# A change to a kernel

A Trainium2 kernel in raw Bass. Each change is traced through the code before it is run; then its result is given, and at the end why.

## The inputs

From the reference program:

~~~python
kernel_name = 'mk_flamingo_gated_d2_seqx_r4_4f5c08'
~~~

The reference program's inputs, by name, type and shape:

~~~text
x: float32 [8, 100, 256]
ctx_1024: float32 [8, 361, 256]
g_xattn: float32 [2]
g_ffn: float32 [2]
L0_xattn_w_ref: float32 [256, 512]
L0_xattn_b_ref: float32 [512]
L0_xattn_w_attn: float32 [256, 768]
L0_xattn_b_attn: float32 [768]
L0_xattn_w_proj: float32 [256, 256]
L0_xattn_b_proj: float32 [256]
L0_ffn_clip_x: float32 [1]
L0_ffn_clip_down: float32 [1]
L0_ffn_w_gate: float32 [704, 256]
L0_ffn_w_up: float32 [704, 256]
L0_ffn_w_down: float32 [256, 704]
L1_xattn_w_q: float32 [256, 256]
L1_xattn_b_q: float32 [256]
L1_xattn_w_k: float32 [256, 256]
L1_xattn_b_k: float32 [256]
L1_xattn_w_v: float32 [256, 256]
L1_xattn_b_v: float32 [256]
L1_xattn_w_o: float32 [256, 256]
L1_xattn_b_o: float32 [256]
L1_ffn_gate_w: float32 [256, 8]
L1_ffn_gate_b: float32 [8]
L1_ffn_w1: float32 [8, 256, 1024]
L1_ffn_b1: float32 [8, 1024]
L1_ffn_w2: float32 [8, 1024, 256]
L1_ffn_b2: float32 [8, 256]
~~~

## The kernel

This version passes the check below. Parts that the changes do not touch are left out, as marked.

~~~python
from contextlib import ExitStack
import concourse.bass as bass
from concourse import mybir
ALU = mybir.AluOpType
ACT = mybir.ActivationFunctionType
F32 = mybir.dt.float32
F16 = mybir.dt.float16
X = mybir.AxisListType.X
XY = mybir.AxisListType.XY
P = 128
WS = 16.0
MAGIC = 12582912.0
EPS = 1e-5
QMAX = 127.0
BIG = 32768.0
def flamingo(nc, x, ctx_seq, g_xattn, g_ffn,
# ... lines 17 to 20 left out
    B, T, D = x.shape
    TC = ctx_seq.shape[1]
    NT = B * T
    H = 16
    DH = D // H
    KC = D // P
    NTILE = -(-NT // P)
# ... lines 28 to 30 left out
    NI = w_gate.shape[0]
    NIB = -(-NI // P)
    LASTI = NI - (NIB - 1) * P
    E = w1.shape[0]
    DF = w1.shape[2]
    FC = DF // P
    CH = -(-TC // 3)
    CSZ = [CH, (TC - CH) // 2, (TC - CH) // 2]
    COFF = [0, CSZ[0], CSZ[0] + CSZ[1]]
    KROWS = 4 * DH
# ... lines 41 to 45 left out
    GW = HG * VW
# ... lines 47 to 56 left out
    with top:
        def sb(name, shape, dt=F32, es=top):
            return es.enter_context(nc.sbuf_tensor(name, shape, dt))
        def sem(name):
            return top.enter_context(nc.semaphore(name))
        PS = top.enter_context(nc.psum_tensor("PS", [P, 8, 512], F32))
# ... lines 63 to 66 left out
        misc = [PS[:, 5, :], PS[:, 6, :], PS[:, 7, :]]
        xr = sb("xr", [P, NTILE, D])
        xn = sb("xn", [P, NTILE, D])
        xTh = sb("xTh", [P, KC, NT], F16)
        xTl = sb("xTl", [P, KC, NT], F16)
        ident = sb("ident", [P, P])
# ... lines 73 to 79 left out
        tg = sb("tg", [P, 4])
# ... lines 81 to 85 left out
        bpr = sb("bpr", [P, 2, D])
# ... lines 87 to 98 left out
        magic = sb("magic", [P, 2])
# ... lines 100 to 110 left out
        s_dve = sem("vector_step")
# ... lines 112 to 116 left out
        s_wd = sem("wide_product_done")
        s_wh = sem("wide_high_half_done")
        s_wf = sem("wide_tile_freed")
# ... lines 120 to 122 left out
        s_mf = sem("misc_bank_freed")
# ... lines 124 to 135 left out
        s_nm = [sem(f"max_row_loaded{p}") for p in range(2)]
# ... lines 137 to 161 left out
        def pool_rstd(pool, k):
            pool.wait_ge(s_var, k + 1)
            nc.gpsimd.tensor_tensor(rstd[:, :], veps[:, :], mhalf[:, :], ALU.pow).then_inc(s_rstd, 1)
        def transpose_rows(pe, n, kc, k=None):
            for t, (t0, tn) in enumerate(TT):
                if k is not None:
                    pe.wait_ge(s_xn, k * NTILE + t + 1)
                last = nc.tensor.transpose(wide[n % 4][:, t0:t0 + tn], xn[0:tn, t, kc * P:(kc + 1) * P],
                                           ident[0:tn, 0:tn])
            last.then_inc(s_wd, 1)
        def project_T(pe, n, wh, wl, mb):
# ... lines 173 to 177 left out
            last.then_inc(s_wd, 1)
        def wide_hi(act, n, dst, bias=None):
            act.wait_ge(s_wd, n + 1)
            src = wide[n % 4][:, 0:NT]
            if bias is None:
                nc.scalar.activation(dst, src, ACT.Copy).then_inc(s_wh, 1)
            else:
                nc.scalar.activation(dst, src, ACT.Identity, bias=bias).then_inc(s_wh, 1)
        def wide_lo(dve, n, hi, dst, bias=None, nh=None):
            dve.wait_ge(s_wh, (n if nh is None else nh) + 1)
            src = wide[n % 4][:, 0:NT]
            if bias is None:
                nc.vector.tensor_tensor(dst, src, hi, ALU.subtract).then_inc(s_wf, 1)
            else:
# ... lines 192 to 197 stand in the diff
        KSa = sb("KS", [P, 2, H, S0], F16, es_att)
        KS = [KSa[0:KROWS + 1, p] for p in range(2)]
        QS = [sb(f"QS{p}", [KROWS + 1, H, T], F16, es_att) for p in range(2)]
        PT = sb("PT", [P, 4, H, T], F32, es_att)
        qh = sb("qh", [P, KC, NT], F16, es_att)
        ql = sb("ql", [P, KC, NT], F16, es_att)
        aallw = sb("aall", [P, B, D], F32, es_att)
        aall = aallw[0:T]
        mx = [sb(f"mx{p}", [T, H], F32, es_att) for p in range(2)]
        nm = [sb(f"nm{p}", [H, T], F16, es_att) for p in range(2)]
# ... lines 208 to 218 stand in the diff
        Vs = sb("Vs", [T, B, H, VW], F32, es_a)
        wah = sb("wah", [P, KC, 3 * D], F16, es_a)
        wal = sb("wal", [P, KC, 3 * D], F16, es_a)
        wrh = sb("wrh", [P, KC, D], F16, es_a)
        wrl = sb("wrl", [P, KC, D], F16, es_a)
# ... lines 224 to 310 left out
        def pe_PV(pe, j, o, h, layer, stn, mkn, nrn):
# ... lines 312 to 325 left out
            dst = pv_bank[0:GW, g * T:(g + 1) * T]
# ... lines 327 to 346 left out
        def act_hi_K(act, j, o, k, n):
# ... lines 348 to 351 left out
            nc.scalar.activation(kc_[l][p][:, 0, mb, :], misc[MBANK[UK + k]][:, 0:TC], ACT.Identity,
                                 bias=bcol[:, 2 + l, mb:mb + 1]).then_inc(s_mh, 1)
        def act_exp(act, j, o, t, layer, stn):
# ... lines 355 to 358 left out
            if layer == 0:
                kn, bias = (T, 0.0) if c == 0 else (CSZ[c - 1], ctxb[0:CSZ[c - 1], 0:1])
            else:
                kn, bias = CSZ[c], 0.0
# ... lines 363 to 412 left out
        def sp_ctx(sp, j, o):
            p = o % 2
            b = 2 * j + o
            src = ctx_seq[bass.ds(b, 1), :, :].rearrange("a t d -> (a t) d")
# ... lines 417 to 429 left out
        def sp_stack_in(sp, j, o, mb, dst, dram, own):
# ... lines 431 to 433 left out
            if own:
                src = dram[hs, :, :, bass.ds(b * T, T)].rearrange("h d s t -> (d s) h t")
            else:
                src = dram[bass.ds(b, 1), hs].rearrange("b h d s t -> (d s) (b h) t")
# ... lines 438 to 443 left out
        def sp_stack1(sp, j, o, mb, keys=True, queries=True):
# ... lines 445 to 449 left out
        with nc.Block() as block:
            @block.sync
            def _(sp):
# ... lines 453 to 493 left out
                def round0(j, u, ctx, keys, nxt):
# ... lines 495 to 501 left out
                    if ctx:
                        sp.wait_ge(s_mf, n0 + 2)
                        sp_ctx(sp, j, u + 4)
                    if keys:
                        sp.wait_ge(s_mf, n0 + 4)
                        sp_keys_out(sp, j, u + 2, 0)
                        sp.wait_ge(s_mf, n0 + 6)
# ... lines 509 to 511 left out
                    if nxt:
                        sp.wait_ge(s_mf, n1 + 1)
                        sp.dma_start(QS[1 - p][KROWS:KROWS + 1, :, :], nm[1 - p][:, :]).then_inc(s_nm[1 - p], 16)
# ... lines 515 to 517 left out
                    if nxt:
                        sp.wait_ge(s_mf, n1 + 4)
                        sp.dma_start(v1_dram[bass.ds(2 * j + u + 1, 1)].rearrange("b p n -> (b p) n"),
                                     V1s[1 - p][:, :, :, :].rearrange("p c h v -> p (c h v)")).then_inc(s_v1w[1 - p], 16)
                with sp.Fori(0, B // 2 - 2) as j:
                    for u in range(2):
# ... lines 524 to 533 stand in the diff
                nc.gpsimd.memset(xr[:, FULL, :], 0.0).then_inc(s_pad, 1)
                nc.gpsimd.memset(ident[:, :], 0.0)
                nc.gpsimd.memset(krow[:, :], WS * WS)
# ... lines 537 to 542 left out
                nc.gpsimd.memset(magic[:, 1:2], -MAGIC).then_inc(s_const, 1)
                pool.wait_ge(s_const, 1)
                nc.gpsimd.affine_select(out=ident[:, :], in_=ident[:, :], compare_op=ALU.not_equal, fill=1.0,
                                        base=0, pattern=[[-1, P]], channel_multiplier=1).then_inc(s_const, 1)
                nc.gpsimd.affine_select(out=bigid[:, :], in_=bigid[:, :], compare_op=ALU.not_equal, fill=BIG,
                                        base=0, pattern=[[-1, T]], channel_multiplier=1).then_inc(s_const, 1)
                nc.gpsimd.affine_select(out=maskv[:, 0:T], in_=maskv[:, 0:T], compare_op=ALU.is_ge, fill=-BIG,
                                        base=0, pattern=[[-1, T]], channel_multiplier=1).then_inc(s_const, 1)
# ... lines 551 to 558 left out
                def masks(j, u):
                    for g in range(H // HG):
                        hs = slice(g * HG, (g + 1) * HG)
                        pool.wait_ge(s_exp, 16 * (2 * j + u) + 4 * g + 2)
                        pool.sem_inc(s_mb, 1)
                        nc.gpsimd.affine_select(out=PT[0:T, 0, hs, :], in_=PT[0:T, 0, hs, :], compare_op=ALU.is_ge,
                                                fill=0.0, base=0, pattern=[[0, HG], [1, T]], channel_multiplier=-1)
# ... lines 566 to 574 stand in the diff
                        (bcol[:, 0, :], b_attn[0:D].rearrange("(k p) -> p k", p=P)),
                        (bcol[:, 1, :], b_attn[D:2 * D].rearrange("(k p) -> p k", p=P)),
# ... lines 577 to 582 left out
                    act.dma_start(dst, src, allow_slow_non_contiguous=k <= 4).then_inc(s_bias, 16)
                act.wait_ge(s_wr[0], 16)
                nc.scalar.activation(wah[:, :, :], r_attn, ACT.Copy, scale=WS).then_inc(s_wh8, 1)
                for kc in range(KC):
                    wide_hi(act, kc, xTh[:, kc, :])
                for dst, src in (
# ... lines 589 to 594 left out
                    act.dma_start(dst, src).then_inc(s_small, 16)
# ... lines 596 to 605 left out
                nc.scalar.activation(gwh[:, :, :], gwr[:, :, :], ACT.Copy, scale=WS).then_inc(s_wh8, 1)
                nc.scalar.activation(tg[:, :], gts[:, :], ACT.Tanh)
                nc.scalar.activation(clipt[:, :], clips[:, :], ACT.Tanh, scale=0.5).then_inc(s_tanh, 1)
                for n, dsts in ((8, (w1kh[:, 0], wvh[:, :, 1])), (9, (w1kh[:, 1], wph[:, 1]))):
                    act.wait_ge(s_wd, n + 1)
# ... lines 611 to 614 left out
                for o in range(2):
                    for kc in range(KC):
                        act_hi_T(act, 0, o, kc, 6 * o + kc)
                    for k in range(4):
# ... lines 619 to 628 stand in the diff
                                act_hi_T(act, j, u + 2, k, n0 + k)
                            else:
                                act_hi_K(act, j, u + 2, k - 2, n0 + k)
                    act_evac(act, j, u, 0)
                with act.Fori(0, B // 2 - 1) as j:
# ... lines 634 to 640 stand in the diff
                for kc in range(KC):
                    transpose_rows(pe, kc, kc, 0)
# ... lines 643 to 649 left out
                for n in range(2):
# ... lines 651 to 657 left out
                    last.then_inc(s_wd, 1)
                pe.wait_ge(s_wr[2], 64)
                for n in range(2):
                    pe.wait_ge(s_wf, 8 + n - 3)
                    for i in range(2):
                        for kc in range(KC):
                            for ob in range(KC):
                                o0 = 512 * i + kc * D + ob * P
                                last = nc.tensor.transpose(wide[(8 + n) % 4][:, o0:o0 + P],
                                                           r_l1[2 * n + i][:, ob, kc * P:(kc + 1) * P], ident[:, :])
                    last.then_inc(s_wd, 1)
# ... lines 669 to 678 left out
                for h in range(H):
                    pe_SM(pe, 0, 0, h, 0, 0)
# ... lines 681 to 687 stand in the diff
                        if t == 4:
                            pe.wait_ge(s_vsb[u], 16 * (j + 1))
                        pe_ST(pe, j, u, t, 0, 0, 0)
                        if keys and t in TKS:
                            k = TKS[t]
                            if k < 2:
                                pe_T(pe, j, u + 2, k, n0 + k)
                            else:
                                pe_K(pe, j, u + 2, k - 2, n0 + k, n0 + 1)
                        if nxt:
                            for _ in range(SMH[t]):
                                pe_SM(pe, j, u + 1, h, 0, 0)
# ... lines 700 to 705 stand in the diff
                    for i in range(4):
                        pe_PV(pe, j, u, 12 + i, 0, 0, 0, 0)
                        if nxt and i == 0:
                            pe_V(pe, j, u + 1, 0, n1 + 1)
# ... lines 710 to 721 stand in the diff
                layernorm_stats(dve)
                layernorm_rows(dve, 0)
                dve.wait_ge(s_bias, 16 * 8)
                nc.vector.tensor_scalar(brow[:, :, :], brow[:, :, :], WS, None, ALU.mult)
                nc.vector.tensor_scalar(bcol[:, :, :], bcol[:, :, :], WS, None, ALU.mult).then_inc(s_biasp, 1)
                dve.wait_ge(s_wh8, 1)
                nc.vector.scalar_tensor_tensor(out=wal[:, :, :], in0=r_attn, scalar=WS, in1=wah[:, :, :],
                                               op0=ALU.mult, op1=ALU.subtract).then_inc(s_split, 1)
# ... lines 730 to 780 left out
                def round0(j, u, keys, nxt):
                    i = 2 * j + u
                    n0 = 16 + 10 * i
                    nh0 = 12 + 6 * i
                    h = 0
                    for t in range(16):
                        if keys and t in TKS:
                            k = TKS[t]
                            if k == 2 and not (isinstance(j, int) and i < 2):
                                pass
                            if k < 2:
                                dve_lo_T(dve, j, u + 2, k, n0 + k, nh0 + k)
                            else:
                                dve_lo_K(dve, j, u + 2, k - 2, n0 + k, nh0 + k)
                        if nxt:
                            for _ in range(SMH[t]):
                                dve_max(dve, j, u + 1, h, 0, 0)
                                h += 1
                        if nxt and t == NSTEP:
                            n1 = n0 + (UN if keys else 0)
                            dve_N(dve, j, u + 1, n1)
                    if nxt:
                        for c in range(3):
                            dve_V(dve, j, u + 1, c, n1 + 1 + c)
                    dve_norm(dve, j, u, 0)
                with dve.Fori(0, B // 2 - 1) as j:
# ... lines 807 to 814 stand in the diff
        U = {name: 10 + k for k, name in enumerate(PLAN)}
        HALVES = ["a0", "a1", "q_x0", "q_x1", "q0", "q1", "o_a0", "o_a1", "m_x0", "m_x1"]
        UH = {name: 8 + k for k, name in enumerate(HALVES)}
        def W(name):
            return wide[U[name] % 4]
        def pe_free(pe, name):
            pe.wait_ge(s_wf, U[name] - 3)
        def pe_attT(pe, kc, name):
            pe_free(pe, name)
            for b in range(B):
                o0 = 512 * (b // 4) + (b % 4) * T
                last = nc.tensor.transpose(W(name)[:, o0:o0 + T], aall[:, b, kc * P:(kc + 1) * P], ident[0:T, 0:T])
            last.then_inc(s_wd, 1)
        def act_attT(act, kc, name):
            act.wait_ge(s_wd, U[name] + 1)
            src = W(name).rearrange("p (a n) -> p a n", a=2)[:, :, 0:4 * T]
            nc.scalar.activation(aTh[:, kc, :].rearrange("p (a n) -> p a n", a=2), src, ACT.Copy).then_inc(s_wh, 1)
        def dve_attT(dve, kc, name):
            dve.wait_ge(s_wh, UH[name] + 1)
            src = W(name).rearrange("p (a n) -> p a n", a=2)[:, :, 0:4 * T]
            nc.vector.tensor_tensor(aTl[:, kc, :].rearrange("p (a n) -> p a n", a=2), src,
                                    aTh[:, kc, :].rearrange("p (a n) -> p a n", a=2), ALU.subtract).then_inc(s_wf, 1)
        def pe_out_proj(pe, l, names):
            for t, (t0, tn) in enumerate(TT):
                if t % 4 == 0:
                    pe_free(pe, names[t // 4])
                o0 = (t % 4) * D
                for kc in range(KC):
                    last = split3(pe, W(names[t // 4])[0:tn, o0:o0 + D], aTh[:, kc, t0:t0 + tn],
                                  aTl[:, kc, t0:t0 + tn], wph[:, l, kc, :], wpl[:, l, kc, :], kc == 0, kc == KC - 1)
                if t % 4 == 3 or t == FULL:
# ... lines 846 to 859 stand in the diff
                o0 = (t0 % 4) * D
                ins = nc.vector.scalar_tensor_tensor(
                    out=xr[0:rows, t0:t1, :], in0=W(name)[0:rows, o0:o0 + (t1 - t0) * D].rearrange(
                        "p (t d) -> p t d", d=D), scalar=scalar[0:rows, :], in1=xr[0:rows, t0:t1, :],
                    op0=ALU.mult, op1=ALU.add)
# ... lines 865 to 867 left out
                else:
                    ins.then_inc(s_dve, 1)
                    step[0] += 1
                    dve.wait_ge(s_dve, step[0])
        def pe_max_bcast(pe, nm_, nb_, k):
            pe.wait_ge(s_am, k)
            pe_free(pe, nm_)
            nc.tensor.transpose(W(nm_)[0:1, 0:P], small[:, 2:3], ident[:, :]).then_inc(s_wd, 1)
            pe.wait_ge(s_wf, U[nm_] + 1)
            nc.tensor.matmul(W(nb_)[:, 0:1], ones[0:1, :], row1[:, :], start=True, stop=True).then_inc(s_wd, 1)
        def dve_max_bcast(dve, nm_, nb_, clip, col):
            dve.wait_ge(s_wd, U[nm_] + 1)
            nc.vector.tensor_reduce(row1[:, :], W(nm_)[0:1, 0:P], X, ALU.max).then_inc(s_wf, 1)
            dve.wait_ge(s_wd, U[nb_] + 1)
            nc.vector.tensor_scalar(small[:, col:col + 1], W(nb_)[:, 0:1], clip, None, ALU.mult).then_inc(s_wf, 1)
            dve.wait_ge(s_wf, U[nb_] + 1)
            nc.vector.reciprocal(small[:, col + 1:col + 2], small[:, col:col + 1]).then_inc(s_dve, 1)
            step[0] += 1
# ... lines 886 to 899 stand in the diff
        hid = PTf[:, 0:3, :].rearrange("p c n -> p (c n)")[:, 0:NIB * NT].rearrange("p (i n) -> p i n", i=NIB)
# ... lines 901 to 909 stand in the diff
        s_hq = sem("hidden_rounded")
# ... lines 911 to 923 stand in the diff
            @block.scalar
# ... lines 925 to 939 stand in the diff
                    act.wait_ge(s_wd, U[f"gate{ib}"] + 1)
                    if ib >= 2:
                        act.wait_ge(s_wf, U[f"up{ib - 2}"] + 1)
                    nc.scalar.activation(th[ib % 2][0:n, :], W(f"gate{ib}")[0:n, 0:NT], ACT.Tanh,
                                         scale=fac[0:n, 0, ib:ib + 1]).then_inc(s_th, 1)
                for ib in range(NIB):
                    n = P if ib < NIB - 1 else LASTI
                    act.wait_ge(s_hq, ib + 1)
                    nc.scalar.activation(hq[0:n, ib, :], hid[0:n, ib, :], ACT.Identity, bias=magic[0:n, 1:2]
                                         ).then_inc(s_hz, 1)
            @block.tensor
            def _(pe):
                for kc in range(KC):
# ... lines 953 to 978 stand in the diff
                                            start=True, stop=True)
                last.then_inc(s_wd, 1)
                pe_max_bcast(pe, "xm", "xb", 1)
# ... lines 982 to 985 left out
                pe.wait_ge(s_wf, U["x1"] + 1)
                for ib in range(NIB):
                    n = P if ib < NIB - 1 else LASTI
                    for m, wt in (("gate", wgT), ("up", wuT)):
# ... lines 990 to 995 left out
                        last.then_inc(s_wd, 1)
                pe_max_bcast(pe, "hm", "hb", 2)
                pe_free(pe, "y1")
                for ib in range(NIB):
                    n = P if ib < NIB - 1 else LASTI
                    pe.wait_ge(s_hz, ib + 1)
                    for t, (t0, tn) in enumerate(TT):
# ... lines 1003 to 1006 left out
                        if ib == NIB - 1 and t in (3, FULL):
                            last.then_inc(s_wd, 1)
            @block.vector
            def _(dve):
                def link(ins):
                    ins.then_inc(s_dve, 1)
# ... lines 1013 to 1051 stand in the diff
                link(nc.vector.tensor_scalar(xn[:, :, :], xn[:, :, :], small[:, 5:6], MAGIC, ALU.mult, ALU.add))
                nc.vector.tensor_scalar(xn[:, :, :], xn[:, :, :], MAGIC + QMAX, MAGIC - QMAX - 1.0, ALU.min, ALU.max
                                        ).then_inc(s_xq, 1)
                link(nc.vector.tensor_scalar(fac[:, 0, :], wm[:, 0:NIB], small[:, 4:5], 0.5, ALU.mult, ALU.mult))
                nc.vector.tensor_scalar(fac[:, 1, :], wm[:, NIB:2 * NIB], small[:, 4:5], None, ALU.mult).then_inc(s_sc, 1)
                dve.wait_ge(s_sc, 1)
                link(nc.vector.tensor_tensor(fac[:, 2, :], fac[:, 0, :], fac[:, 1, :], ALU.mult))
                for kc in range(KC):
                    dve.wait_ge(s_wd, U[f"x{kc}"] + 1)
                    nc.vector.tensor_scalar(xTh[:, kc, :], W(f"x{kc}")[:, 0:NT], -MAGIC, None, ALU.add).then_inc(s_wf, 1)
                link(nc.vector.memset(hmx[:, :], 0.0))
                for ib in range(NIB):
# ... lines 1064 to 1069 left out
                    dve.wait_ge(s_wd, U[f"up{ib}"] + 1)
                    nc.vector.scalar_tensor_tensor(out=hid[0:n, ib, :], in0=hid[0:n, ib, :],
                                                   scalar=fac[0:n, 2, ib:ib + 1], in1=W(f"up{ib}")[0:n, 0:NT],
                                                   op0=ALU.mult, op1=ALU.mult).then_inc(s_wf, 1)
                    dve.wait_ge(s_wf, U[f"up{ib}"] + 1)
                    link(nc.vector.tensor_reduce(hmx[0:n, ib:ib + 1], hid[0:n, ib, :], X, ALU.max,
                                                 apply_absolute_value=True))
                nc.vector.tensor_reduce(small[:, 2:3], hmx[:, :], X, ALU.max).then_inc(s_am, 1)
# ... lines 1078 to 1085 left out
                for name, rows, t0, t1 in tile_groups("y0", "y1"):
                    dve.wait_ge(s_wd, U[name] + 1)
                    o0 = (t0 % 4) * D
                    ins = nc.vector.tensor_tensor(
# ... lines 1090 to 1094 left out
                    else:
                        link(ins)
                    link(nc.vector.tensor_tensor(xr[0:rows, t0:t1, :], xr[0:rows, t0:t1, :], xn[0:rows, t0:t1, :],
# ... lines 1098 to 1105 stand in the diff
        w2l = [sb(f"w2l{p}", [P, FC, D], F16, es_m) for p in range(2)]
        s_w1 = sem("expert_w1_loaded")
# ... lines 1108 to 1113 left out
        MN = 80
# ... lines 1115 to 1119 left out
        def sp_w1(sp, e):
            sp.dma_start(w1r[:, :, :], w1[bass.ds(e, 1)].rearrange("e (k p) n -> p (e k) n", p=P)).then_inc(s_w1, 16)
        def sp_w2(sp, e):
            sp.dma_start(w2r[:, :, :], w2[bass.ds(e, 1)].rearrange("e (p f) n -> p (e f) n", f=FC)).then_inc(s_w2, 16)
        def act_w1(act, e, p):
            act.wait_ge(s_w1, 16 * (e + 1))
            nc.scalar.activation(w1h[p][:, :, :, :], w1r[:, :, :].rearrange("p k (m c) -> p k c m", c=FC), ACT.Copy,
                                 scale=WS).then_inc(s_w1h, 1)
# ... lines 1128 to 1144 left out
        with nc.Block() as block:
            @block.sync
            def _(sp):
# ... lines 1148 to 1156 left out
                    sp_halves_out(sp, q_dram, (qh, ql), mb, QSLOTS, s_qw)
                sp.wait_ge(s_qw, QB + 16 * 4)
# ... lines 1159 to 1168 stand in the diff
                    if nxt:
                        sp.wait_ge(s_std, STN + NST1 * i + 6)
# ... lines 1171 to 1175 left out
                    if nxt:
                        sp.wait_ge(s_mf, MN + i + 2)
                        sp.dma_start(QS[1 - p][KROWS:KROWS + 1, :, :], nm[1 - p][:, :]).then_inc(s_nm[1 - p], 16)
# ... lines 1179 to 1186 left out
            def _(pool):
                pool_rstd(pool, 2)
            @block.scalar
            def _(act):
                for kc in range(KC):
                    wide_hi(act, U[f"q_x{kc}"], xTh[:, kc, :])
                for mb in range(KC):
                    wide_hi(act, U[f"q{mb}"], qh[:, mb, :], bcol[:, 4, mb:mb + 1])
                act_w1(act, 0, 0)
                act_w2(act, 0, 0)
                def round1(j, o, first):
                    for t in range(NST1):
                        act_exp(act, j, o, t, 1, STN)
                    act_evac(act, j, o, NBN)
                round1(0, 0, True)
                with act.Fori(0, B // 2 - 1) as j:
                    for o in (1, 2):
                        round1(j, o, False)
                round1(B // 2 - 1, 1, False)
                act_w1(act, 1, 1)
            @block.tensor
            def _(pe):
# ... lines 1209 to 1245 left out
            def _(dve):
                layernorm_stats(dve)
                layernorm_rows(dve, 2)
                for kc in range(KC):
# ... lines 1250 to 1255 stand in the diff
                dve_w1(dve, 0, 0)
                dve_w2(dve, 0, 0)
                def round1(j, o, first, nxt):
                    i = 2 * j + o
                    for h in range(H):
                        if nxt:
                            dve_max(dve, j, o + 1, h, 1, SMN)
                        if h == 1 and not first:
                            dve_norm(dve, j, o - 1, NBN)
                    if nxt:
                        dve_N(dve, j, o + 1, MN + i + 1)
                round1(0, 0, True, True)
                with dve.Fori(0, B // 2 - 1) as j:
                    for o in (1, 2):
                        round1(j, o, False, True)
                round1(B // 2 - 1, 1, False, False)
                dve_norm(dve, B // 2 - 1, 1, NBN)
                dve_w1(dve, 1, 1)
        lg = sb("lg", [P, NTILE, E])
        sc = sb("sc", [P, NTILE, E])
        rk = sb("rk", [P, NTILE, E])
        red = sb("red", [P, NTILE])
        cmp_ = sb("cmp", [P, NTILE, E, E])
# ... lines 1279 to 1285 stand in the diff
                    for k in range(2))
        af = aallw[:, :, :].rearrange("p b d -> p (b d)")
        rr = [af[:, 0:NT], af[:, NT:2 * NT], qh[:, :, :].rearrange("p k n -> p (k n)").bitcast(F32)]
# ... lines 1289 to 1301 left out
        with nc.Block() as block:
            @block.sync
            def _(sp):
                def round_w(e, first, second):
                    if first:
                        sp.wait_ge(s_w1l, e + 2)
                        sp_w1(sp, e + 2)
                    if second:
                        sp.wait_ge(s_w2l, e + 1)
                        sp_w2(sp, e + 1)
                with sp.Fori(0, E // 2 - 1) as j:
                    for u in range(2):
                        round_w(2 * j + u, True, True)
                round_w(E - 2, False, True)
                for t, (t0, tn) in enumerate(TT):
                    sp.wait_ge(s_ya, YB + NTILE * (E - 1) + t + 1)
                    sp.dma_start(of[t0:t0 + tn, :], xr[0:tn, t, :]).then_inc(s_out, 16)
                sp.wait_ge(s_out, 16 * NTILE)
            @block.gpsimd
            def _(pool):
                nc.gpsimd.memset(low[:, :, :], 1.0).then_inc(s_low, 1)
                pool.wait_ge(s_low, 1)
                nc.gpsimd.affine_select(out=low[:, :, :], in_=low[:, :, :], compare_op=ALU.is_gt, fill=0.0, base=0,
                                        pattern=[[1, E], [-1, E]], channel_multiplier=0).then_inc(s_low, 1)
                pool_rstd(pool, 3)
                def lows(j, u, n0):
                    for f in range(FC):
                        n = n0 + f
                        pool.wait_ge(s_hh, n + 1)
                        nc.gpsimd.tensor_tensor(hTl[u][:, f, :], rr[f % 3][:, :], hTh[u][:, f, :], ALU.subtract
                                                ).then_inc(s_hl, 1)
                with pool.Fori(0, E // 2) as j:
                    for u in range(2):
                        lows(j, u, FC * (2 * j + u))
            @block.scalar
            def _(act):
                for kc in range(KC):
                    act_attT(act, kc, f"o_a{kc}")
                for kc in range(KC):
                    wide_hi(act, U[f"m_x{kc}"], xTh[:, kc, :])
                act.wait_ge(s_lg, 1)
                nc.scalar.activation(sc[:, :, :], lg[:, :, :], ACT.Exp).then_inc(s_ex, 1)
                def highs(e, q):
                    for f in range(FC):
                        act.wait_ge(s_r, FC * e + f + 1)
                        nc.scalar.activation(hTh[q][:, f, :], rr[f % 3][:, :], ACT.Copy).then_inc(s_hh, 1)
                highs(0, 0)
                with act.Fori(0, E // 2 - 1) as j:
                    for u in range(2):
                        highs(2 * j + u + 1, 1 - u)
                        act_w1(act, 2 * j + u + 2, u)
                        act_w2(act, 2 * j + u + 1, 1 - u)
                highs(E - 1, 1)
                act_w2(act, E - 1, 1)
            @block.tensor
            def _(pe):
# ... lines 1358 to 1419 left out
            def _(dve):
                def link(ins):
                    ins.then_inc(s_dve, 1)
                    step[0] += 1
                    dve.wait_ge(s_dve, step[0])
# ... lines 1425 to 1434 left out
                for rows, t0, t1 in ((P, 0, FULL), (LAST, FULL, NTILE)):
                    ins = nc.vector.scalar_tensor_tensor(
# ... lines 1437 to 1516 left out
~~~

## The check

Each version is built for the chip and then run in the instruction-level simulator with its race detector on. The run must end, and the outputs must be finite and agree with the reference within bounds. A version can fail by a data race, a semaphore race, a deadlock, NaN or inf, wrong values, a read of memory that it has not written, or a refusal by the build. The simulator fills memory that was never written with NaN and refuses most reads of bytes that still belong to an earlier tile.

## Change 1, to the kernel above

~~~diff
--- before.py
+++ after.py
@@ -192,6 +192,14 @@
                 nc.vector.scalar_tensor_tensor(out=dst, in0=src, scalar=bias, in1=hi, op0=ALU.add,
                                                op1=ALU.subtract).then_inc(s_wf, 1)
         step = [0]
+        def dve_bias_in(dve, l):
+            nc.vector.tensor_scalar(bpr[:, l, :], bpr[:, l, :], tg[:, l:l + 1], None, ALU.mult).then_inc(s_dve, 1)
+            step[0] += 1
+            dve.wait_ge(s_dve, step[0])
+            nc.vector.tensor_tensor(xr[:, :, :], xr[:, :, :], bpr[:, l:l + 1, :].to_broadcast([P, NTILE, D]),
+                                    ALU.add).then_inc(s_dve, 1)
+            step[0] += 1
+            dve.wait_ge(s_dve, step[0])
         es_att = top.enter_context(ExitStack())
         bigid = sb("bigid", [T, T], F16, es_att)
         maskv = sb("maskv", [T, 2 * T], F16, es_att)
@@ -208,11 +216,29 @@
         rden = sb("rden", [T, H], F32, es_att)
         pvs = sb("pvs", [GW, H // HG * T], F32, es_att)
         Vc = [sb(f"Vc{p}", [CH, 3, H, VS], F32, es_att) for p in range(2)]
+        RD = max(NI, 2 * TC)
+        share = sb("share", [P, 2 * NIB * D + KC * RD], F32, es_att)
+        rg, ru = (share[:, m * NIB * D:(m + 1) * NIB * D].rearrange("p (i d) -> p i d", i=NIB) for m in range(2))
+        rd_ = share[:, 2 * NIB * D:].rearrange("p (k n) -> p k n", k=KC)
+        cn = [rg[0:CH, 3 * p:3 * p + 3, :] for p in range(2)]
+        kc_ = [[r[:, :, :].rearrange("p a d -> p (a d)")[:, p * 2 * TC:(p + 1) * 2 * TC].bitcast(F16).rearrange(
+            "p (s k t) -> p s k t", s=2, k=KC) for p in range(2)] for r in (ru, rd_)]
+        kfree = KSa[:, 0, :, :].rearrange("p h s -> p (h s)")
+        wgT, wuT = (kfree[:, m * KC * NI:(m + 1) * KC * NI].rearrange("p (k i) -> p k i", k=KC) for m in range(2))
+        wdT = kfree[:, 2 * KC * NI:2 * KC * NI + NIB * D].rearrange("p (i d) -> p i d", i=NIB)
+        wm = sb("wm", [P, 2 * NIB + KC], F32, es_att)
+        winv = sb("winv", [P, 2 * NIB + KC], F32, es_att)
+        WPIECES = ([(m, kc, ibs) for m in range(2) for kc in range(KC) for ibs in ((0, 1, 2, 3), (4, 5))]
+                   + [(2, 0, ibs) for ibs in ((0, 1), (2, 3), (4, 5))])
+        s_fw = sem("block_weights_loaded")
+        s_fm = sem("block_weight_maxima_taken")
+        s_fs = sem("block_weight_scales_made")
+        s_fq = sem("block_weights_rounded")
+        s_ft = sem("block_weights_turned")
+        s_fc = sem("block_weights_in_fp16")
         es_a = es_att.enter_context(ExitStack())
-        cn = [sb(f"cn{p}", [CH, 3, D], F32, es_a) for p in range(2)]
         cTh = [sb(f"cTh{p}", [P, KC, TC], F16, es_a) for p in range(2)]
         cTl = [sb(f"cTl{p}", [P, KC, TC], F16, es_a) for p in range(2)]
-        kc_ = [[sb(f"kc{l}{p}", [P, 2, KC, TC], F16, es_a) for p in range(2)] for l in range(2)]
         V1s = [xn[0:CH, :, :].rearrange("p t d -> p (t d)")[:, p * 3 * H * VW:(p + 1) * 3 * H * VW].rearrange(
             "p (c h v) -> p c h v", c=3, h=H) for p in range(2)]
         skh, skl = aTh, aTl
@@ -524,10 +550,16 @@
                         round0(j, u, True, True, True)
                 for u in range(2):
                     round0(B // 2 - 2, u, False, True, True)
-                round0(B // 2 - 1, 0, False, False, True)
                 for p in range(2):
                     for l in range(2):
                         sp.wait_ge(s_kw[l][p], KW * B // 2)
+                FI = (NIB - 1) * P
+                for dst, src in ((rg, w_gate), (ru, w_up)):
+                    sp.dma_start(dst[:, 0:NIB - 1, :], src[0:FI, :].rearrange("(i p) d -> p i d", p=P)).then_inc(s_fw, 16)
+                    sp.dma_start(dst[0:LASTI, NIB - 1, :], src[FI:NI, :]).then_inc(s_fw, 16)
+                sp.dma_start(rd_[:, :, 0:NI], w_down.rearrange("(k p) n -> p k n", p=P)).then_inc(s_fw, 16)
+                round0(B // 2 - 1, 0, False, False, True)
+                for p in range(2):
                     sp.wait_ge(s_v1w[p], 16 * B // 2)
             @block.gpsimd
             def _(pool):
@@ -566,9 +598,11 @@
                         nc.gpsimd.affine_select(out=PT[0:T, 1, hs, :], in_=PT[0:T, 1, hs, :],
                                                 compare_op=ALU.not_equal, fill=0.0, base=0,
                                                 pattern=[[0, HG], [-1, T]], channel_multiplier=1).then_inc(s_msk, 1)
-                with pool.Fori(0, B // 2) as j:
+                with pool.Fori(0, B // 2 - 1) as j:
                     for u in range(2):
                         masks(j, u)
+                masks(B // 2 - 1, 0)
+                masks(B // 2 - 1, 1)
             @block.scalar
             def _(act):
                 for k, (dst, src) in enumerate((
@@ -619,10 +653,24 @@
                         act_hi_K(act, 0, o, k, 6 * o + 2 + k)
                 act.wait_ge(s_wf, 10)
                 act.wait_ge(s_split, 2)
-                def round0(j, u, keys):
+                def rounding(k):
+                    if k == 0:
+                        act.wait_ge(s_fs, 1)
+                    if k < 2 * NIB:
+                        r, ib = (rg, ru)[k // NIB], k % NIB
+                        n = P if ib < NIB - 1 else LASTI
+                        piece = r[0:n, ib, :]
+                    else:
+                        n, piece = P, rd_[:, k - 2 * NIB, 0:NI]
+                    nc.scalar.activation(piece, piece, ACT.Identity, bias=magic[0:n, 0:1],
+                                         scale=winv[0:n, k:k + 1]).then_inc(s_fq, 1)
+                def round0(j, u, keys, weights=False):
                     n0 = 16 + 10 * (2 * j + u)
                     for t in range(16):
                         act_exp(act, j, u, t, 0, 0)
+                        if weights and 4 <= t < 4 + NIB + KC // 2:
+                            rounding(2 * (t - 4))
+                            rounding(2 * (t - 4) + 1)
                         if keys and t in TKS:
                             k = TKS[t]
                             if k < 2:
@@ -634,7 +682,7 @@
                     for u in range(2):
                         round0(j, u, True)
                 for u in range(2):
-                    round0(B // 2 - 1, u, False)
+                    round0(B // 2 - 1, u, False, u == 1)
             @block.tensor
             def _(pe):
                 pe.wait_ge(s_const, 5)
@@ -681,7 +729,22 @@
                 pe_N(pe, 0, 0, 0, 15, 15)
                 pe.wait_ge(s_kr, 32)
                 pe.wait_ge(s_mf, 16)
-                def round0(j, u, keys, nxt):
+                def turning(k):
+                    m, kc, ibs = WPIECES[k]
+                    if k >= 3:
+                        pe.wait_ge(s_fc, k - 2)
+                    pe.wait_ge(s_fq, min((m + 1) * NIB, 2 * NIB) if m < 2 else 2 * NIB + KC)
+                    for i, ib in enumerate(ibs):
+                        n = P if ib < NIB - 1 else LASTI
+                        if m < 2:
+                            last = nc.tensor.transpose(misc[k % 3][:, i * P:i * P + n],
+                                                       (rg, ru)[m][0:n, ib, kc * P:(kc + 1) * P], ident[0:n, 0:n])
+                        else:
+                            for q in range(KC):
+                                last = nc.tensor.transpose(misc[k % 3][0:n, i * D + q * P:i * D + (q + 1) * P],
+                                                           rd_[:, q, ib * P:ib * P + n], ident[:, :])
+                    last.then_inc(s_ft, 1)
+                def round0(j, u, keys, nxt, weights=False):
                     n0 = 16 + 10 * (2 * j + u)
                     h = 0
                     for t in range(16):
@@ -700,6 +763,8 @@
                                 h += 1
                         if t >= 4:
                             pe_PV(pe, j, u, t - 4, 0, 0, 0, 0)
+                        if weights and t >= 9:
+                            turning(t - 9)
                         if nxt and t == NSTEP:
                             n1 = n0 + (UN if keys else 0)
                             pe_N(pe, j, u + 1, 0, n1, n1 - 1)
@@ -710,12 +775,15 @@
                     if nxt:
                         for c in (1, 2):
                             pe_V(pe, j, u + 1, c, n1 + 1 + c)
+                    if weights:
+                        for k in range(7, len(WPIECES)):
+                            turning(k)
                     pe_turn(pe, j, u, 0)
                 with pe.Fori(0, B // 2 - 1) as j:
                     for u in range(2):
                         round0(j, u, True, True)
                 round0(B // 2 - 1, 0, False, True)
-                round0(B // 2 - 1, 1, False, False)
+                round0(B // 2 - 1, 1, False, False, True)
             @block.vector
             def _(dve):
                 dve.wait_ge(s_x, 32)
@@ -807,8 +875,37 @@
                     for u in range(2):
                         round0(j, u, True, True)
                 round0(B // 2 - 1, 0, False, True)
+                nc.vector.memset(wm[:, :], 1.0).then_inc(s_fm, 1)
+                dve.wait_ge(s_fm, 1)
+                dve.wait_ge(s_fw, 16 * 5)
+                for r, base in ((rg, 0), (ru, NIB)):
+                    nc.vector.tensor_reduce(wm[:, base:base + NIB - 1], r[:, 0:NIB - 1, :], X, ALU.max,
+                                            apply_absolute_value=True)
+                    nc.vector.tensor_reduce(wm[0:LASTI, base + NIB - 1:base + NIB], r[0:LASTI, NIB - 1:NIB, :], X,
+                                            ALU.max, apply_absolute_value=True)
+                nc.vector.tensor_reduce(wm[:, 2 * NIB:], rd_[:, :, 0:NI], X, ALU.max,
+                                        apply_absolute_value=True).then_inc(s_fm, 1)
+                dve.wait_ge(s_fm, 2)
+                nc.vector.tensor_scalar(wm[:, :], wm[:, :], 1.0 / QMAX, None, ALU.mult).then_inc(s_fm, 1)
+                dve.wait_ge(s_fm, 3)
+                nc.vector.reciprocal(winv[:, :], wm[:, :]).then_inc(s_fs, 1)
+                dve_bias_in(dve, 0)
+                for k, (m, kc, ibs) in enumerate(WPIECES):
+                    dve.wait_ge(s_ft, k + 1)
+                    if m < 2:
+                        c0, c1 = ibs[0] * P, min(NI, (ibs[-1] + 1) * P)
+                        last = nc.vector.tensor_scalar((wgT, wuT)[m][:, kc, c0:c1], misc[k % 3][:, 0:c1 - c0], -MAGIC,
+                                                       None, ALU.add)
+                    elif ibs[-1] < NIB - 1:
+                        last = nc.vector.tensor_scalar(wdT[:, ibs[0]:ibs[-1] + 1, :].rearrange("p i d -> p (i d)"),
+                                                       misc[k % 3][:, 0:2 * D], -MAGIC, None, ALU.add)
+                    else:
+                        nc.vector.tensor_scalar(wdT[:, ibs[0], :], misc[k % 3][:, 0:D], -MAGIC, None, ALU.add)
+                        last = nc.vector.tensor_scalar(wdT[0:LASTI, ibs[1], :], misc[k % 3][0:LASTI, D:2 * D], -MAGIC,
+                                                       None, ALU.add)
+                    last.then_inc(s_fc, 1)
                 round0(B // 2 - 1, 1, False, False)
-        PLAN = (["a0", "a1", "p0", "p1", "g0", "g1", "u0", "u1", "d0", "d1", "sd", "xm", "xb", "x0", "x1"]
+        PLAN = (["a0", "a1", "p0", "p1", "sd", "xm", "xb", "x0", "x1"]
                 + [f"{m}{ib}" for ib in range(NIB) for m in ("gate", "up")]
                 + ["hm", "hb", "y0", "y1", "q_x0", "q_x1", "q0", "q1",
                    "o_a0", "o_a1", "o_p0", "o_p1", "m_x0", "m_x1", "rt", "ct", "b0", "b1"])
@@ -846,14 +943,6 @@
                     last.then_inc(s_wd, 1)
         def tile_groups(name0, name1):
             return [(name0, P, 0, 4), (name1, P, 4, FULL), (name1, LAST, FULL, NTILE)]
-        def dve_bias_in(dve, l):
-            nc.vector.tensor_scalar(bpr[:, l, :], bpr[:, l, :], tg[:, l:l + 1], None, ALU.mult).then_inc(s_dve, 1)
-            step[0] += 1
-            dve.wait_ge(s_dve, step[0])
-            nc.vector.tensor_tensor(xr[:, :, :], xr[:, :, :], bpr[:, l:l + 1, :].to_broadcast([P, NTILE, D]),
-                                    ALU.add).then_inc(s_dve, 1)
-            step[0] += 1
-            dve.wait_ge(s_dve, step[0])
         def dve_residual(dve, names, scalar):
             for name, rows, t0, t1 in tile_groups(*names):
                 dve.wait_ge(s_wd, U[name] + 1)
@@ -886,14 +975,6 @@
             dve.wait_ge(s_dve, step[0])
         es_a.close()
         es_f = es_att.enter_context(ExitStack())
-        rg = sb("rg", [P, NIB, D], F32, es_f)
-        ru = sb("ru", [P, NIB, D], F32, es_f)
-        rd_ = sb("rd_", [P, KC, NI], F32, es_f)
-        wgT = sb("wgT", [P, KC, NI], F16, es_f)
-        wuT = sb("wuT", [P, KC, NI], F16, es_f)
-        wdT = sb("wdT", [P, NIB, D], F16, es_f)
-        wm = sb("wm", [P, 2 * NIB + KC], F32, es_f)
-        winv = sb("winv", [P, 2 * NIB + KC], F32, es_f)
         dgd = sb("dgd", [P, KC, P], F32, es_f)
         sdb = sb("sdb", [P, D], F32, es_f)
         th = [sb(f"th{k}", [P, NT], F32, es_f) for k in range(2)]
@@ -901,9 +982,6 @@
         hq = sb("hq", [P, NIB, NT], F16, es_f)
         fac = sb("fac", [P, 4, NIB], F32, es_f)
         hmx = sb("hmx", [P, NIB], F32, es_f)
-        s_fw = sem("block_weights_loaded")
-        s_fs = sem("block_weight_scales_made")
-        s_fq = sem("block_weights_rounded")
         s_am = sem("row_maxima_taken")
         s_sc = sem("scale_made")
         s_th = sem("tanh_made")
@@ -911,13 +989,6 @@
         s_hz = sem("hidden_in_fp16")
         s_xq = sem("rows_rounded")
         with nc.Block() as block:
-            @block.sync
-            def _(sp):
-                FI = (NIB - 1) * P
-                for dst, src in ((rg, w_gate), (ru, w_up)):
-                    sp.dma_start(dst[:, 0:NIB - 1, :], src[0:FI, :].rearrange("(i p) d -> p i d", p=P)).then_inc(s_fw, 16)
-                    sp.dma_start(dst[0:LASTI, NIB - 1, :], src[FI:NI, :]).then_inc(s_fw, 16)
-                sp.dma_start(rd_[:, :, :], w_down.rearrange("(k p) n -> p k n", p=P)).then_inc(s_fw, 16)
             @block.gpsimd
             def _(pool):
                 pool_rstd(pool, 1)
@@ -925,15 +996,6 @@
             def _(act):
                 for kc in range(KC):
                     act_attT(act, kc, f"a{kc}")
-                act.wait_ge(s_fs, 1)
-                for r, base in ((rg, 0), (ru, NIB)):
-                    for ib in range(NIB):
-                        n = P if ib < NIB - 1 else LASTI
-                        nc.scalar.activation(r[0:n, ib, :], r[0:n, ib, :], ACT.Identity, bias=magic[0:n, 0:1],
-                                             scale=winv[0:n, base + ib:base + ib + 1]).then_inc(s_fq, 1)
-                for k in range(KC):
-                    nc.scalar.activation(rd_[:, k, :], rd_[:, k, :], ACT.Identity, bias=magic[:, 0:1],
-                                         scale=winv[:, 2 * NIB + k:2 * NIB + k + 1]).then_inc(s_fq, 1)
                 act.wait_ge(s_sc, 1)
                 for ib in range(NIB):
                     n = P if ib < NIB - 1 else LASTI
@@ -953,26 +1015,7 @@
                     pe_attT(pe, kc, f"a{kc}")
                 pe.wait_ge(s_wf, U["a1"] + 1)
                 pe_out_proj(pe, 0, ("p0", "p1"))
-                for m, r, base in (("g", rg, 0), ("u", ru, NIB)):
-                    pe.wait_ge(s_fq, base + NIB)
-                    for kc in range(KC):
-                        pe_free(pe, f"{m}{kc}")
-                        for ib in range(NIB):
-                            n = P if ib < NIB - 1 else LASTI
-                            last = nc.tensor.transpose(W(f"{m}{kc}")[:, ib * P:ib * P + n],
-                                                       r[0:n, ib, kc * P:(kc + 1) * P], ident[0:n, 0:n])
-                        last.then_inc(s_wd, 1)
-                pe.wait_ge(s_fq, 2 * NIB + KC)
-                for ib in range(NIB):
-                    n = P if ib < NIB - 1 else LASTI
-                    name = f"d{ib // 4}"
-                    if ib % 4 == 0:
-                        pe_free(pe, name)
-                    for k in range(KC):
-                        o0 = (ib % 4) * D + k * P
-                        last = nc.tensor.transpose(W(name)[0:n, o0:o0 + P], rd_[:, k, ib * P:ib * P + n], ident[:, :])
-                    if ib in (3, NIB - 1):
-                        last.then_inc(s_wd, 1)
+                pe.wait_ge(s_fm, 4)
                 pe_free(pe, "sd")
                 for k in range(KC):
                     last = nc.tensor.matmul(W("sd")[:, k * P:(k + 1) * P], ones[:, :], dgd[:, k, :],
@@ -1013,39 +1056,18 @@
                     step[0] += 1
                     dve.wait_ge(s_dve, step[0])
                 link(nc.vector.memset(small[:, :], 0.0))
-                nc.vector.memset(wm[:, :], 1.0)
-                dve_bias_in(dve, 0)
                 for kc in range(KC):
                     dve_attT(dve, kc, f"a{kc}")
-                dve.wait_ge(s_fw, 16 * 5)
-                for r, base in ((rg, 0), (ru, NIB)):
-                    nc.vector.tensor_reduce(wm[:, base:base + NIB - 1], r[:, 0:NIB - 1, :], X, ALU.max,
-                                            apply_absolute_value=True)
-                    nc.vector.tensor_reduce(wm[0:LASTI, base + NIB - 1:base + NIB], r[0:LASTI, NIB - 1:NIB, :], X,
-                                            ALU.max, apply_absolute_value=True)
-                link(nc.vector.tensor_reduce(wm[:, 2 * NIB:], rd_[:, :, :], X, ALU.max, apply_absolute_value=True))
-                link(nc.vector.tensor_scalar(wm[:, :], wm[:, :], 1.0 / QMAX, None, ALU.mult))
-                nc.vector.reciprocal(winv[:, :], wm[:, :]).then_inc(s_fs, 1)
                 for k in range(KC):
-                    nc.vector.tensor_scalar(dgd[:, k, :], ident[:, :], wm[:, 2 * NIB + k:2 * NIB + k + 1], None, ALU.mult)
+                    last = nc.vector.tensor_scalar(dgd[:, k, :], ident[:, :], wm[:, 2 * NIB + k:2 * NIB + k + 1], None,
+                                                   ALU.mult)
+                last.then_inc(s_fm, 1)
                 dve_residual(dve, ("p0", "p1"), tgs[:, 0:1])
                 layernorm_stats(dve)
                 layernorm_rows(dve, 1)
                 dve.wait_ge(s_xn, 2 * NTILE)
                 nc.vector.tensor_reduce(small[:, 2:3], xn[:, :, :], XY, ALU.max, apply_absolute_value=True
                                         ).then_inc(s_am, 1)
-                for m, wt in (("g", wgT), ("u", wuT)):
-                    for kc in range(KC):
-                        dve.wait_ge(s_wd, U[f"{m}{kc}"] + 1)
-                        nc.vector.tensor_scalar(wt[:, kc, :], W(f"{m}{kc}")[:, 0:NI], -MAGIC, None, ALU.add
-                                                ).then_inc(s_wf, 1)
-                dve.wait_ge(s_wd, U["d0"] + 1)
-                nc.vector.tensor_scalar(wdT[:, 0:4, :].rearrange("p i d -> p (i d)"), W("d0")[:, 0:4 * D], -MAGIC, None,
-                                        ALU.add).then_inc(s_wf, 1)
-                dve.wait_ge(s_wd, U["d1"] + 1)
-                nc.vector.tensor_scalar(wdT[:, 4, :], W("d1")[:, 0:D], -MAGIC, None, ALU.add)
-                nc.vector.tensor_scalar(wdT[0:LASTI, 5, :], W("d1")[0:LASTI, D:2 * D], -MAGIC, None, ALU.add
-                                        ).then_inc(s_wf, 1)
                 dve.wait_ge(s_wd, U["sd"] + 1)
                 nc.vector.tensor_copy(sdb[:, :], W("sd")[:, 0:D]).then_inc(s_wf, 1)
                 dve_max_bcast(dve, "xm", "xb", clipt[:, 0:1], 4)
@@ -1098,8 +1120,8 @@
                                                  ALU.add))
         es_f.close()
         es_m = es_att.enter_context(ExitStack())
-        w1r = sb("w1r", [P, KC, DF], F32, es_m)
-        w2r = sb("w2r", [P, FC, D], F32, es_m)
+        w1r = share[:, 0:KC * DF].rearrange("p (k n) -> p k n", k=KC)
+        w2r = share[:, KC * DF:KC * DF + FC * D].rearrange("p (f n) -> p f n", f=FC)
         w1h = [sb(f"w1h{p}", [P, KC, FC, P], F16, es_m) for p in range(2)]
         w1l = [sb(f"w1l{p}", [P, KC, FC, P], F16, es_m) for p in range(2)]
         w2h = [sb(f"w2h{p}", [P, FC, D], F16, es_m) for p in range(2)]
@@ -1159,10 +1181,10 @@
                 for o in range(2):
                     for mb in range(KC):
                         sp_stack1(sp, 0, o, mb, keys=False)
+                sp.wait_ge(s_mf, MN + 1)
+                sp.dma_start(QS[0][KROWS:KROWS + 1, :, :], nm[0][:, :]).then_inc(s_nm[0], 16)
                 sp.wait_ge(s_w1l, 1)
                 sp_w1(sp, 1)
-                sp.wait_ge(s_mf, MN + 1)
-                sp.dma_start(QS[0][KROWS:KROWS + 1, :, :], nm[0][:, :]).then_inc(s_nm[0], 16)
                 def round1(j, u, keys, nxt):
                     p = u % 2
                     i = 2 * j + u
@@ -1250,6 +1272,7 @@
                     wide_lo(dve, U[f"q_x{kc}"], xTh[:, kc, :], xTl[:, kc, :], None, UH[f"q_x{kc}"])
                 for mb in range(KC):
                     wide_lo(dve, U[f"q{mb}"], qh[:, mb, :], ql[:, mb, :], bcol[:, 4, mb:mb + 1], UH[f"q{mb}"])
+                nc.vector.memset(KS[0][KROWS:KROWS + 1, :, 0:TC], WS * WS)
                 for h in range(H):
                     dve_max(dve, 0, 0, h, 1, SMN)
                 dve_N(dve, 0, 0, MN)
@@ -1279,7 +1302,7 @@
         eqq = sb("eqq", [P, NTILE, E, E])
         low = sb("low", [P, E, E])
         cs = sb("cs", [P, NTILE, E])
-        cT = sb("cT", [E, NT])
+        cT = xn[0:E, :, :].rearrange("p t d -> p (t d)")[:, 0:NT]
         hA = PTf.rearrange("p c n -> p (c n)").bitcast(F16)
         hB = KSa[:, :, :, :].rearrange("p a h s -> p (a h s)")
         hTh, hTl = ([h_[:, k * FC * NT:(k + 1) * FC * NT].rearrange("p (f n) -> p f n", f=FC) for h_ in (hA, hB)]
~~~

### Trace

1. Hunks in order.
- `dve_bias_in` moves up, after `step = [0]`; it touches bpr, tg, xr, s_dve.
- `share` is added. rg, ru and rd_ become views of it; cn aliases rg, and kc_ aliases ru and rd_. wgT, wuT and wdT become views of `KSa[:, 0]`. wm and winv move to es_att; s_fm, s_ft, s_fc are new.
- SP loads the block weights after the s_kw waits and before its last round.
- Pool `masks` is peeled for the last pair.
- ACT gains `rounding`, PE gains `turning` in misc[k % 3], and DVE gains maxima, scales, the bias and 11 evacuations.
- PLAN loses six names; the FFN block loses the matching code.
- w1r and w2r become views of share; the nm DMA moves ahead of `sp_w1(sp, 1)`; DVE refills row KROWS of KS[0]; cT becomes a view of xn.

2. Shapes. The code shows D = H*DH with KC = 2 blocks, so D = 256; wdT indices show NIB = 6. cn[p] takes rg rows 3p..3p+2, which fills 6 exactly. kc_ takes 2*TC fp32 per p, 4*TC in all; rd_ has KC*RD >= 4*TC, which fits, and ru has 1536, which needs TC <= 384 (CH <= 128 gives that). The bitcast gives 4*TC fp16 = s2 * k2 * TC. The shapes agree.

3. Can the weight DMA land on cn or kc_ while they are in use? SP waits `s_kw[l][p], KW * B // 2` for both layers and slots, the full count, so every kc_ read by a DMA has landed. Each keys DMA followed an s_mf wait, hence DVE's low half, ACT's high half and the K product. `pe_K(..., n0 + 1)` follows the context transposes that read cn. The V products appear after K and their operands are left out, but cTh/cTl are the transposed context. `ctx` is False from pair B//2-2 on, so no later load enters cn. Ordered.

4. Can the moved s_kw waits block SP? The last keys go out in `round0(B // 2 - 2, u, False, True, True)`, before the waits. SP then issues five DMAs, +80 on s_fw, and goes on to the last round without waiting for them. Nothing circular there.

5. DVE chain. `memset(wm)` takes s_fm to 1, the last reduce to 2, the scaling to 3, dgd to 4, where PE waits in the FFN block. s_fw is awaited at 16*5. Maxima use `[0:LASTI]` for the partial block and `[:, :, 0:NI]` of rd_, so no stale cn byte or gap up to RD is read. winv has columns 0..13, and `rounding(k)` uses k..k+1. Unloaded rows of wm hold 1.0, so the reciprocal is finite.

6. Rounding trips. t = 4 does k = 0, 1; t = 7 does 6, 7; t = 10 does 12, 13, since 4 + 6 + 1 = 11 ends the range. s_fq ends at 14 = 2*NIB+KC. PE: t = 9 waits s_fq 6 (ACT finished t = 6), turning(4) at t = 13 waits 12 (t = 9), turning(8), after the loop, waits 14 (t = 10). ACT at t never needs a later PE turning.

7. Does the circle DVE → ACT → PE → DVE close on itself? DVE reaches s_fs after its round (last, 0), whose `dve_norm` needs `pe_turn` of u = 0, which PE issues before round u = 1. DVE then waits s_ft 1..11, while PE waits `s_fc, k - 2`: turning(3) needs 1, turning(10) needs 8, each from a piece already turned. DVE's own last round holds only `dve_norm`, whose `pe_turn` comes after turning(10). No cycle.

8. PSUM. misc banks 5 and 6 were last used by V products of u = 1 and bank 7 by its `pe_N`, read by DVE in `dve_V` and `dve_N` of round (last, 0). turning(0..2) carries no s_fc wait, but s_fq >= 6 follows s_fs, which follows those reads in DVE's FIFO. The later pieces wait for the evacuation of the bank. Widths: four blocks 512 columns, two D blocks 512, one bank. The PSUM page forbids engines sharing a bank at once; here PE and DVE are on different k % 3 or ordered. The bank of `pe_turn` is in left-out lines; the misc count per round, 2+4+1+3 = 10, leaves no place for it in misc.

9. KS[0] overwritten by wgT. Its last readers are the u = 0 score products; PE issues turning(0) after them, MATMULs complete in program order, and DVE waits s_ft. Round u = 1 reads KS[1]. Row KROWS (64) is lost, so layer 1 would read integers there; `nc.vector.memset(KS[0][KROWS:KROWS + 1, :, 0:TC], WS * WS)` refills it, start partition 64, one row. PE's use of that row waits on nm, sent after `s_mf, MN + 1`, which comes from `dve_N` behind the memset. Rows 0..63 come by DMA in left-out lines of that same block, after the FFN. The FFN's PE reads wgT before that block begins.

10. Extent of kfree: 4*NI + 1536 against H*S0; S0 is left out. tile_groups needs FULL > 4, so NT > 640 and T > 80 with B <= 8 in the two-half layout; the hTl view of KSa implies 2*H*S0 >= 2*FC*NT, so for FC = 8 H*S0 exceeds 5120, above 4*768 + 1536 = 4608.

11. Moved bias. tg is made by ACT before its rounds, and DVE has since waited on later ACT work. The bpr load's wait is in left-out lines. xr has no other visible writer in that stretch; step[0] and s_dve stay a straight-line count outside the Fori.

12. PLAN. a0 = 10, p0 = 12, p1 = 13, sd = 14, xm = 15. `pe_free("sd")` waits 11, a0's release; DVE frees a0, a1, p0, p1, sd in that order, so s_wf matches. q_x0..q1 become 35..38, slots 3, 0, 1, 2; queries reach the score products only through q_dram after both halves were evacuated, so moved slots do not meet misc. b0, b1 move to slots 3, 0; the last block's bank use is left out.

13. share for experts: KC*DF + FC*D = 4*DF against 3072 + 2*RD; with NI > 640 that covers DF = 1024. FFN reads none of share. cT in xn: its source comes after the transposes of xn's rows, and NT <= NTILE*D. SBUF totals cannot be formed; cT and w1r/w2r give space back.

14. Weighing. No visible fault stands. Riskiest is the DVE write of wgT over KS[0] with its lost row, closed by the memset and by `dve.wait_ge(s_ft, k + 1)`. What remains are unseen lines: bpr's load wait, the last block's banks, space. The forecast is a pass.

Verdict before the run: it passes the check (chance of passing: 77 in 100).

### Result

The version passed the check.

## Why change 1 passed

A near version failed with a data race:

~~~text
RaceCondition: Single-core race (core 0)
READ(dgd) without proper synchronization with prior op WRITE(dgd) which is DVE instruction #329, but this READ is only synchronized with DVE instructions through #328.
Prior Instruction I-3103 : DVE TensorScalarPtr out=[dt.float32@dgd_set:[[256, 128], [1, 128]]] in=[dt.float32@ident_set:[[128, 128], [1, 128]], dt.float32@wm_set+12:[[14, 128], [1, 1]]] op0=AluOpType.mult reverse0=False op1=AluOpType.bypass reverse1=False apply_transpose=False is_tensor_scalar_addr=False is_scalar_tensor_tensor=False is_tensor_tensor_scan=False negate_second_output=False 
[cut]
~~~

From that version to this one (the hunks that bear on the fault; 5 others are left out):

~~~diff
--- before.py
+++ after.py
@@ -1012,4 +1016,5 @@
                 pe.wait_ge(s_wf, U["a1"] + 1)
                 pe_out_proj(pe, 0, ("p0", "p1"))
+                pe.wait_ge(s_fm, 4)
                 pe_free(pe, "sd")
                 for k in range(KC):
@@ -1055,5 +1060,7 @@
                     dve_attT(dve, kc, f"a{kc}")
                 for k in range(KC):
-                    nc.vector.tensor_scalar(dgd[:, k, :], ident[:, :], wm[:, 2 * NIB + k:2 * NIB + k + 1], None, ALU.mult)
+                    last = nc.vector.tensor_scalar(dgd[:, k, :], ident[:, :], wm[:, 2 * NIB + k:2 * NIB + k + 1], None,
+                                                   ALU.mult)
+                last.then_inc(s_fm, 1)
                 dve_residual(dve, ("p0", "p1"), tgs[:, 0:1])
                 layernorm_stats(dve)
~~~

The weak place is `dgd`. DVE writes it with two `tensor_scalar` instructions, and PE reads it in the "sd" matmuls. Before the change, `PLAN` gave sd index 20, so `pe_free(pe, "sd")` waited for `s_wf` 17. That count is reached by the release of u0, which DVE made after the `dgd` writes, so the bank wait ordered the data as well.

With the six names removed, sd is index 14 and the same call waits for 11, the release of a0. The strongest DVE wait visible before it is `pe.wait_ge(s_wf, U["a1"] + 1)`, which is 12. Both releases come from `dve_attT`, ahead of the `dgd` loop.

The near version had neither `last.then_inc(s_fm, 1)` nor `pe.wait_ge(s_fm, 4)`. Its message fits exactly: the `dgd` read is synchronized only through DVE #328, likely the a1 release. #329 is the `dgd` write that takes its scalar at `wm_set+12`, column 2*NIB, so k = 0.

Here the last `dgd` write raises `s_fm` from 3 to 4 and PE waits for 4. The rule comes from the message and, for the chip, from the Trainium skill's architecture page: engines run independently and meet only through semaphores.

The trace in hindsight. The forecast was right. Step 5 holds the deciding fact in one clause: "dgd to 4, where PE waits in the FFN block". Step 12 correctly works out that `pe_free("sd")` "waits 11, a0's release", but never joins this to `dgd`: the old wait of 17 had covered those writes and the new one does not. Step 14 then ranks another access as riskiest.

Steps 8, 10, 11, 12 and 13 lean on left-out lines: the bank of `pe_turn`, S0, the bpr load's wait, the layout of `wide` and the last block's operands. The pass settles those doubts for the simulator; a chip was not run.

To carry over. When entries are removed from a numbered plan of PSUM slots, recompute each wait derived from an index and list what else the old, later wait had ordered. SBUF operands such as `dgd` may have relied on it and then need a wait that covers their writes.
